# A change to a kernel

A Trainium2 kernel in raw Bass for eight cores. Each change is traced through the code before it is run; then its result is given, and at the end why.

## The inputs

From the reference program:

~~~python
kernel_name = 'mk_prb_d1_jaxref_4096_321ca8'
def setup_inputs(seed: int = 0):
    np.random.seed(seed)
    _w = jnp.asarray
    def _L0_attn_setup():
        import jax, jax.numpy as jnp
        import numpy as np
        H = 4096
        NH = 32
        QR = 1536
        KVR = 512
        RD = 64
        ND = 128
        VD = 128
        QK = RD + ND
        EPS = 1e-06
        THETA = 10000.0
        B, S = (2, 1024)
        def rmsnorm(x, w):
            norm = jnp.sqrt(jnp.sum(x * x, axis=-1, keepdims=True)) * x.shape[-1] ** (-0.5)
            return x / (norm + EPS) * w
        def rope_cos_sin(seq_len):
            inv_freq = 1.0 / THETA ** (jnp.arange(0, RD, 2, dtype=jnp.float32) / RD)
            t = jnp.arange(seq_len, dtype=jnp.float32)
            freqs = jnp.outer(t, inv_freq)
            emb = jnp.concatenate([freqs, freqs], -1)
            return (jnp.cos(emb), jnpp_cos_sin_dummy() if False else jnp.sin(emb))
        def rotate_half(x):
            x1, x2 = jnp.split(x, 2, axis=-1)
            return jnp.concatenate([-x2, x1], axis=-1)
        key = jax.random.key(seed)
        ks = jax.random.split(key, 8)
        sc = 0.02
        return {'hidden_states': jax.random.normal(ks[0], (B, S, H), jnp.float32), 'w_qa': jax.random.normal(ks[1], (H, QR), jnp.float32) * sc, 'g_qa': jnp.ones((QR,), jnp.float32), 'w_qb': jax.random.normal(ks[2], (QR, NH * QK), jnp.float32) * sc, 'w_kva': jax.random.normal(ks[3], (H, KVR + RD), jnp.float32) * sc, 'g_kva': jnp.ones((KVR,), jnp.float32), 'w_kvb': jax.random.normal(ks[4], (KVR, NH * (ND + VD)), jnp.float32) * sc, 'w_o': jax.random.normal(ks[5], (NH * VD, H), jnp.float32) * sc}
    _L0_attn_in = _L0_attn_setup()
    def _L0_ffn_setup():
        import jax, jax.numpy as jnp
        import numpy as np
        OUT, IN, RANK = (4096, 4096, 1024)
        B, T = (4, 4096)
        key = jax.random.key(seed)
        kx, ku, ks, kv = jax.random.split(key, 4)
        x = jax.random.normal(kx, (B, T, IN), dtype=jnp.float32)
        U = jax.random.normal(ku, (OUT, RANK), dtype=jnp.float32) / np.sqrt(OUT)
        S = jax.random.uniform(ks, (RANK,), dtype=jnp.float32, minval=0.1, maxval=10.0)
        S = jnp.sort(S)[::-1]
        V = jax.random.normal(kv, (IN, RANK), dtype=jnp.float32) / np.sqrt(IN)
        return {'x': x, 'U': U, 'S': S, 'V': V}
    _L0_ffn_in = _L0_ffn_setup()
    _d = {
        "L0_attn_hidden_states": _L0_attn_in["hidden_states"],
        "L0_attn_w_qa": _L0_attn_in["w_qa"],
        "L0_attn_g_qa": _L0_attn_in["g_qa"],
        "L0_attn_w_qb": _L0_attn_in["w_qb"],
        "L0_attn_w_kva": _L0_attn_in["w_kva"],
        "L0_attn_g_kva": _L0_attn_in["g_kva"],
        "L0_attn_w_kvb": _L0_attn_in["w_kvb"],
        "L0_attn_w_o": _L0_attn_in["w_o"],
        "L0_ffn_U": _L0_ffn_in["U"],
        "L0_ffn_S": _L0_ffn_in["S"],
        "L0_ffn_V": _L0_ffn_in["V"],
    }
    _x0 = _d["L0_attn_hidden_states"]
    _d["L0_attn_hidden_states"] = jax.random.normal(jax.random.fold_in(jax.random.key(seed), 1), (2, 4096, 4096), dtype=_x0.dtype)
    del _x0
    return _d
~~~

## The kernel

This version passes the check below. Parts that the changes do not touch are left out, as marked.

~~~python
import math
import numpy as np
from contextlib import ExitStack
import concourse.bass as bass
import concourse.mybir as mybir
from concourse.bass_utils import run_bass_kernel_spmd
F32 = mybir.dt.float32
BF16 = mybir.dt.bfloat16
AF = mybir.ActivationFunctionType
ALU = mybir.AluOpType
AX = mybir.AxisListType
D, QR, KVR, NH, RANK = 4096, 1536, 512, 32, 1024
TO, TB = 1024, 4096
RD, ND, VD = 64, 128, 128
DC, QRC, KVC, RC = D // 128, QR // 128, KVR // 128, RANK // 128
TSB, TSO, NQC, KS, NJ = TB // 128, TO // 128, TO // 512, TB // 128, D // 512
KVW, HW, KW = KVR + RD, ND + RD, ND + VD
# ... lines 18 to 45 stand in the diff
    cosq = din("cosq", (128, TO))
    sinq = din("sinq", (128, TO))
    out = nc.dram_tensor("out", [TO, D], F32, kind="ExternalOutput").ap()
    oT_st = nc.dram_tensor("oT_st", [NH, 128, TO], BF16, kind="Internal").ap()
    with ExitStack() as top:
        E = top.enter_context
        def sem(name):
            return E(nc.semaphore(name))
        def at(name, shape, dt, kb):
            return nc.alloc_sbuf_tensor_at(name, shape, dt, offset=16512 + int(kb * 1024))
# ... lines 56 to 59 left out
        ones_f32 = at("ones_f32", [128, 128], F32, 1.25)
        ident_f32 = at("ident_f32", [128, 128], F32, 1.75)
        const_vals = [EPS_LN, 0.0]
# ... lines 63 to 70 stand in the diff
        cosQ = at("cosQ", [128, TO], BF16, 34.53125)
        sinQ = at("sinQ", [128, TO], BF16, 36.53125)
        ropeP = at("ropeP", [128, TB // 2], BF16, 38.53125)
        q_cnT = at("q_cnT", [128, QRC * TO], BF16, 46.53125)
# ... lines 75 to 82 stand in the diff
        u = at("u", [128, KVP], F32, 82.8125)
        kvn_bf = [at(f"kvn_bf{j}", [128, KVR + 128], BF16, 85.125 + 1.25 * j) for j in range(2)]
        stat = at("stat", [128, 32], F32, 87.625)
# ... lines 86 to 97 stand in the diff
        knopeT = [at("knopeT0", [128, TB], BF16, 154.53125), at("knopeT1", [128, TB], BF16, 90.53125)]
        V1h = [at("V1h0", [128, TB], BF16, 162.53125), at("V1h1", [128, TB], BF16, 98.53125)]
        PT = [at(f"PT{i}", [128, 1024], BF16, 106.53125 + 2 * i) for i in range(4)]
        qnopeT = [at(f"qnopeT{i}", [128, TO], BF16, 114.53125 + 2 * i) for i in range(2)]
        qropeM = [at(f"qropeM{i}", [128, TO], BF16, 118.53125 + 2 * i) for i in range(2)]
        qr = at("qr", [128, TO], BF16, 122.53125)
# ... lines 104 to 119 left out
        oTq = at("oTq", [128, 12 * TO], BF16, 46.53125)
        oTk = at("oTk", [128, 16 * TO], BF16, 2.53125)
        oTc = at("oTc", [128, 2 * TO], BF16, 34.53125)
        wo_buf = [at("wo0", [128, NH * 512], BF16, 154.53125), at("wo1", [128, NH * 512], BF16, 90.53125)]
        uT = [at("uT0", [128, RC * 512], BF16, 186.53125), at("uT1", [128, RC * 512], BF16, 122.53125)]
        xres = [at(f"xres{i}", [128, 512], F32, 130.53125 + 2 * i) for i in range(2)]
# ... lines 126 to 138 stand in the diff
        s_sx, v_sx, v_sa = sem("s_sx"), sem("v_sx"), sem("v_sa")
        v_ssu, s_t1, v_d, v_rd, v_s, v_kvn = (sem(n) for n in ("v_ssu", "s_t1", "v_d", "v_rd", "v_s", "v_kvn"))
        v_krs, v_ro, v_kro, v_dg = sem("v_krs"), sem("v_ro"), sem("v_kro"), sem("v_dg")
        t_kcn, t_krp, s_kct, s_krp, v_cen = sem("t_kcn"), sem("t_krp"), sem("s_kct"), sem("s_krp"), sem("v_cen")
        v_km, v_kda, t_kr2, v_kr2 = sem("v_km"), sem("v_kda"), sem("t_kr2"), sem("v_kr2")
        d_wcol = [sem(f"d_wcol{i}") for i in range(4)]
        d_cq = sem("d_cq")
        t_q, s_sq, v_raw, t_ssq = sem("t_q"), sem("s_sq"), sem("v_raw"), sem("t_ssq")
        s_rt, v_ra, v_re, v_ri, v_rB = sem("s_rt"), sem("v_ra"), sem("v_re"), sem("v_ri"), sem("v_rB")
        t_h, v_h = sem("t_h"), sem("v_h")
        d_wqn = [sem(f"d_wqn{i}") for i in range(2)]
        d_wqr = [sem(f"d_wqr{i}") for i in range(2)]
        d_wkv = [sem(f"d_wkv{i}") for i in range(2)]
        t_k, s_k, s_ksq, t_ks = sem("t_k"), sem("s_k"), sem("s_ksq"), sem("t_ks")
        v_kx, v_kd, t_kb, v_kg = sem("v_kx"), sem("v_kd"), sem("t_kb"), sem("v_kg")
        t_qn, v_qn, v_qsn = sem("t_qn"), sem("v_qn"), sem("v_qsn")
        t_qr, v_qr, v_qsr, v_qc = sem("t_qr"), sem("v_qr"), sem("v_qsr"), sem("v_qc")
        t_pm, v_pm, v_rot = sem("t_pm"), sem("v_pm"), sem("v_rot")
        d_qra, d_qrb = sem("d_qra"), sem("d_qrb")
        t_qq, v_row = sem("t_qq"), sem("v_row")
        v_kk, v_qx, v_qd = sem("v_kk"), sem("v_qx"), sem("v_qd")
        t_v, s_v = sem("t_v"), sem("s_v")
        t_s, s_exp, t_av, v_add = sem("t_s"), sem("s_exp"), sem("t_av"), sem("v_add")
        v_ls, t_l, s_ln, s_rl, v_o = sem("v_ls"), sem("t_l"), sem("s_ln"), sem("s_rl"), sem("v_o")
        d_os = [sem(f"d_os{i}") for i in range(2)]
        d_ot = [sem(f"d_ot{i}") for i in range(8)]
        d_wo = [sem(f"d_wo{i}") for i in range(2)]
        d_wo0 = [sem(f"d_wo0_{i}") for i in range(4)]
        d_u = [sem(f"d_u{i}") for i in range(2)]
        d_xr = [sem(f"d_xr{i}") for i in range(2)]
        d_out = [sem(f"d_out{i}") for i in range(2)]
        t_out, v_out = sem("t_out"), sem("v_out")
        NST = 32
        def adds_done(g):
# ... lines 173 to 190 stand in the diff
            e.wait_ge(d_os[1], 16 * (n // 2))
        def store(e, n):
            j, tc, pb = n // TSO, n % TSO, n % 2
            e.wait_ge(v_out, n + 1)
# ... lines 195 to 206 stand in the diff
                    e.wait_ge(t_s, h * NST)
                    for r in (0, RD):
                        e.dma_start(out=qropeM[1][r:r + RD, :], in_=qrot[RD:2 * RD, :]).then_inc(d_qrb, 16)
                if h == 0:
                    for r in (0, RD):
                        e.dma_start(out=qropeM[1][r:r + RD, :], in_=qrot[RD:2 * RD, :]).then_inc(d_qrb, 16)
# ... lines 213 to 215 left out
                if t < NH and t % 2 == 0:
# ... lines 217 to 219 left out
                    for r in (0, RD):
                        e.dma_start(out=qropeM[0][r:r + RD, :], in_=qrot[0:RD, :]).then_inc(d_qra, 16)
# ... lines 222 to 247 left out
            store(e, NJ * TSO - 1)
            for pb in range(2):
# ... lines 250 to 275 stand in the diff
                            in_=w_kvb[:, t * KW:(t + 1) * KW].rearrange("(c p) m -> p c m", p=128)
                            ).then_inc(d_wkv[wb], 16)
                e.dma_start(out=wqn[wb][:].rearrange("p (c m) -> p c m", c=QRC),
                            in_=w_qb[:, t * HW:t * HW + ND].rearrange("(c p) m -> p c m", p=128)
                            ).then_inc(d_wqn[wb], 16)
            def rotary_weights(k):
                for v in range(2):
                    e.dma_start(out=wqr[k % 2][:].rearrange("p (c m) -> p c m", c=QRC)[:, :, v * 64:v * 64 + 64],
# ... lines 284 to 298 stand in the diff
                    e.wait_ge(t_ssq, NQU)
                    e.dma_start(out=cosQ[:], in_=cosq[:, :]).then_inc(d_cq, 16)
# ... lines 301 to 307 stand in the diff
                if t % 2 == 0:
                    k = t // 2
# ... lines 310 to 318 left out
            for j in range(1, NJ):
# ... lines 320 to 323 left out
                else:
                    e.wait_ge(t_out, (j - 1) * TSO)
                e.dma_start(out=wo_buf[wb][:], in_=w_o[j, :, :]).then_inc(d_wo[wb], 16)
                e.dma_start(out=uT[wb][:], in_=uT_in[j, :, :]).then_inc(d_u[wb], 16)
        def vector_program(e):
            e.memset(ones_bf[:], 1.0).then_inc(v_const, 1)
            e.memset(ones_f32[:], 1.0).then_inc(v_const, 1)
            e.memset(w_kva_bf[:].rearrange("p (c m) -> p c m", c=DC)[:, :, KVW:KVP], 1.0).then_inc(v_const, 1)
            for i, val in enumerate(const_vals):
                e.memset(const_sb[:, i:i + 1], val).then_inc(v_const, 1)
            e.memset(kvn_bf[0][:, KVW:], 0.0).then_inc(v_const, 1)
            e.memset(kvn_bf[1][:, KVR:KVW], 0.0).then_inc(v_const, 1)
            e.wait_ge(v_const, NCONST)
            def chain(it):
                S = 16 * (it % 2)
# ... lines 339 to 357 stand in the diff
                e.scalar_tensor_tensor(nv, nm, nm, sa, ALU.mult, ALU.subtract).then_inc(v_nv, 1)
                e.scalar_tensor_tensor(u[:].rearrange("p (b n) -> p b n", b=2),
                                       cwB[:].rearrange("p (b n) -> p b n", b=2), nm,
                                       kv[:].rearrange("p (b n) -> p b n", b=2)[:, :, 0:KVH],
                                       ALU.mult, ALU.add).then_inc(v_u, 1)
                e.wait_ge(v_u, it + 1)
                e.scalar_tensor_tensor(junk[:], u[:, 0:KVR], 1.0, u[:, 0:KVR], ALU.mult, ALU.mult,
                                       accum_out=ssu).then_inc(v_ssu, 1)
# ... lines 366 to 379 stand in the diff
                                       ).then_inc(v_ro, 1)
                e.wait_ge(s_t1, it + 1)
                e.tensor_scalar(d, t1, r, EPS_RMS, ALU.mult, ALU.add).then_inc(v_d, 1)
# ... lines 383 to 385 left out
                if it >= 2:
                    e.wait_ge(t_krp, it - 1)
                kr = kvn_bf[it % 2][:, KVR + RD * (it % 2):KVW + RD * (it % 2)]
                e.tensor_tensor(kr, ropa[:], ropb[:], ALU.add).then_inc(v_kro, 1)
                e.wait_ge(v_rd, it + 1)
# ... lines 391 to 444 stand in the diff
                    e.reduce_max(grow[:, 8:9], krp_ps[:, 128:256], axis=AX.X).then_inc(v_kr2, 1)
            e.wait_ge(v_kr2, 1)
            def rms(hf):
                c = slice(hf * 512, hf * 512 + 512)
                dev = mrB[:, TO + hf * 512:TO + hf * 512 + 512]
                e.wait_ge(s_rt, hf + 1)
                e.tensor_tensor(rstdB[:, c], rstdB[:, c], dev, ALU.mult).then_inc(v_ra, 1)
                e.wait_ge(v_ra, hf + 1)
                e.tensor_scalar(rstdB[:, c], rstdB[:, c], EPS_RMS, None, ALU.add).then_inc(v_re, 1)
                e.wait_ge(v_re, hf + 1)
                e.reciprocal(rstdB[:, c], rstdB[:, c]).then_inc(v_ri, 1)
                e.wait_ge(v_ri, hf + 1)
                e.tensor_tensor(rstdB[:, c], rstdB[:, c], dev, ALU.mult).then_inc(v_rB, 1)
            for n in range(RC * NQC):
                rc, hf = n // NQC, n % NQC
                e.wait_ge(t_h, n + 1)
                e.scalar_tensor_tensor(h1sT[:, rc * TO + hf * 512:rc * TO + hf * 512 + 512], qu_ps[n % 2][:],
                                       SvT[:, rc:rc + 1], mrB[:, TO + hf * 512:TO + hf * 512 + 512],
                                       ALU.mult, ALU.mult).then_inc(v_h, 1)
# ... lines 464 to 466 left out
            def row_sum(g):
                p, a = g % 16, acc[g // 16 % 2]
                e.wait_ge(s_exp, g + 1)
                if p == 1:
                    if g >= 32:
                        e.wait_ge(v_ls, g // 16 - 1)
                    e.tensor_tensor(a[:], PT[(g - 1) % 4][:], PT[g % 4][:], ALU.add).then_inc(v_add, 1)
                elif p > 1:
                    e.wait_ge(v_add, adds_done(g) - 1)
                    e.tensor_tensor(a[:], a[:], PT[g % 4][:], ALU.add).then_inc(v_add, 1)
                if p == 15:
# ... lines 478 to 481 left out
                    e.tensor_tensor(lsum[:], a[:, 0:512], a[:, 512:1024], ALU.add).then_inc(v_ls, 1)
# ... lines 483 to 490 left out
            for h in range(-1, NH):
                t = h + 1
                for i in range(NST):
# ... lines 494 to 497 left out
                    if t < NH:
# ... lines 499 to 519 left out
                        if i == 13 + 6 * (t % 2):
# ... lines 521 to 523 left out
                            e.tensor_tensor(qsqn[:], qnopeT[t % 2][:], qnopeT[t % 2][:], ALU.mult).then_inc(v_qsn, 1)
                        if t % 2 == 0:
                            if i == 18:
# ... lines 527 to 529 left out
                                e.tensor_tensor(qsqr[:], qr[:], qr[:], ALU.mult).then_inc(v_qsr, 1)
                            if i == 17:
# ... lines 532 to 534 left out
                                e.tensor_tensor(qcos[:], qr[:], cosQ[:], ALU.mult).then_inc(v_qc, 1)
                            if i == 22 or i == 24:
# ... lines 537 to 539 left out
                                e.tensor_tensor(qsin[:, c], av_ps[0][:], sinQ[:, c], ALU.mult).then_inc(v_pm, 1)
                            if i == 25:
# ... lines 542 to 546 left out
                                e.tensor_tensor(qrot[:], qcos[:], qsin[:], ALU.add).then_inc(v_rot, 1)
                        if i == 26:
                            e.wait_ge(t_qq, t + 1)
                            e.reduce_max(kmax[:, 1:2], av_ps[0][:, 0:8], axis=AX.X).then_inc(v_qx, 1)
# ... lines 551 to 553 left out
                        if i == 29:
                            e.wait_ge(t_kb, t + 1)
                            e.reduce_max(grow[:, 10:12], av_ps[0][:, 0:256].rearrange("p (a n) -> p a n", a=2),
                                         axis=AX.X).then_inc(v_kg, 1)
                            e.wait_ge(v_kg, t + 1)
                            e.tensor_tensor(grow[:, 12:13], grow[:, 10:11], grow[:, 11:12], ALU.add).then_inc(v_kk, 1)
                            e.wait_ge(v_kk, t + 1)
                            e.tensor_scalar(grow[:, t % 2:t % 2 + 1], grow[:, 12:13], grow[:, 8:9], -0.5 * SCALE,
                                            ALU.add, ALU.mult).then_inc(v_row, 1)
# ... lines 563 to 566 left out
            for n in range(NJ * TSO):
# ... lines 568 to 571 left out
                    e.wait_ge(d_out[pb], 16 * (n // 2))
                e.tensor_tensor(stage[pb][:], out_ps[n % 4], xres[pb][:], ALU.add).then_inc(v_out, 1)
# ... lines 574 to 603 stand in the diff
                    keys_out(it - 2)
                e.wait_ge(v_nv, it + 1)
                e.activation(stat[:, S + 3:S + 4], stat[:, S + 2:S + 3], AF.Sqrt, scale=-1.0, bias=EPS_LN
                             ).then_inc(s_sd, 1)
# ... lines 608 to 615 stand in the diff
                e.wait_ge(t_q, n + 1)
                if n >= 2:
                    e.wait_ge(t_ssq, n - 1)
                e.activation(qsq[n % 2][:], qu_ps[n % 2][:], AF.Square).then_inc(s_sq, 1)
            e.wait_ge(t_ssq, NQU)
            for hf in range(NQC):
                c = slice(hf * 512, hf * 512 + 512)
                e.activation(rstdB[:, c], ssq_ps[:, c], AF.Sqrt, scale=1.0 / QR).then_inc(s_rt, 1)
            def log_sums(f):
# ... lines 625 to 627 left out
                e.activation(lnl[:], f_ps[f % 2 == 0][:], AF.Ln).then_inc(s_ln, 1)
# ... lines 629 to 633 left out
            for h in range(-1, NH):
                t = h + 1
                for i in range(NST):
                    if i == 0 and 0 <= h:
                        e.wait_ge(t_v, h * 8 + 8)
                        e.activation(V1h[h % 2][:, 7 * 512:], f_ps[1][:], AF.Identity).then_inc(s_v, 1)
# ... lines 640 to 669 left out
                    if h >= 0:
# ... lines 671 to 677 left out
                        e.activation(PT[g % 4][:], s_ps[g % 2][:], AF.Exp, scale=SCALE,
                                     bias=grow[:, h % 2:h % 2 + 1]).then_inc(s_exp, 1)
            log_sums(2 * NH - 1)
            recip(2 * NH - 1)
# ... lines 682 to 698 stand in the diff
                k = kvn_bf[it % 2]
                e.wait_ge(v_kvn, it + 1)
# ... lines 701 to 707 stand in the diff
                i.then_inc(t_kcn, 1)
                if it >= 1:
# ... lines 710 to 750 stand in the diff
                qrc, hf = QUNITS[n]
                e.wait_ge(s_sq, n + 1)
                e.matmul(ssq_ps[:, hf * 512:hf * 512 + 512], ones_bf[:], qsq[n % 2][:], start=(qrc == 0),
# ... lines 754 to 773 stand in the diff
                    e.matmul(krp_ps[:, 128:256], ones_bf[:], kd_a[:], start=True, stop=True,
                             skip_group_check=True).then_inc(t_kr2, 1)
            for n in range(RC * NQC):
                rc, hf = n // NQC, n % NQC
                i = QRC + rc
# ... lines 779 to 783 left out
                unit(NQU + n, wcol[i % 4], hf).then_inc(t_h, 1)
                if n == 0:
                    squares(NQU - 1)
            e.wait_ge(v_u, TSB)
            e.wait_ge(s_kct, TSB)
            e.wait_ge(v_kr2, 1)
            e.wait_ge(s_rt, NQC)
# ... lines 791 to 834 left out
            for h in range(-1, NH):
                t = h + 1
                w = t % 2
                for i in range(NST):
                    if h >= 0 and i % 2 == 0:
                        scores(h * NST + i)
                    if t < NH:
# ... lines 842 to 887 left out
                        else:
# ... lines 889 to 898 left out
                            for slot in (2 * half, 2 * half + 1):
                                ts = n * 4 + slot
                                for c in range(KVC):
                                    m = e.matmul(f_ps[n % 2][:, slot * 128:(slot + 1) * 128],
# ... lines 903 to 905 left out
                                                 skip_group_check=True)
# ... lines 907 to 918 left out
                        if t % 2 == 0 and (i == 21 or i == 23):
# ... lines 920 to 925 left out
                            e.matmul(av_ps[0][:], perm2_bf[:], qr[:, n * 512:n * 512 + 512], start=True, stop=True,
                                     skip_group_check=True).then_inc(t_pm, 1)
                        if i == 25:
# ... lines 929 to 934 left out
                            for k in range(TSO):
                                c = slice(k * 128, k * 128 + 128)
                                e.matmul(av_ps[0][:, k:k + 1], qsqn[:, c], ones_bf[:, 0:1], start=True, stop=False,
                                         skip_group_check=True)
# ... lines 939 to 941 left out
                        if i == 28:
                            e.wait_ge(v_kd, t + 1)
                            e.wait_ge(v_qd, t + 1)
                            e.matmul(av_ps[0][:, 0:256], ones_bf[:], kdiag[:], start=True, stop=True,
                                     skip_group_check=True).then_inc(t_kb, 1)
# ... lines 947 to 1014 left out
def make_consts():
# ... lines 1016 to 1021 left out
    sel = np.zeros((128, 256), dtype=np.float32)
    sel[0:64, 0:128] = 1.0
    sel[64:128, 128:256] = 1.0
    return ident, perm2, sel
# ... lines 1026 to 1040 stand in the diff
def by_partition(w):
    return np.ascontiguousarray(w.reshape(-1, 128, w.shape[1]).transpose(1, 0, 2)).reshape(128, -1)
def column_blocks(w):
    return np.stack([by_partition(w[:, j * 512:(j + 1) * 512]) for j in range(NJ)])
def kernel(L0_attn_hidden_states, L0_attn_w_qa, L0_attn_g_qa, L0_attn_w_qb,
           L0_attn_w_kva, L0_attn_g_kva, L0_attn_w_kvb, L0_attn_w_o,
           L0_ffn_U, L0_ffn_S, L0_ffn_V):
    nc = build_program()
    cols = np.concatenate([np.asarray(L0_attn_w_qa, dtype=np.float32),
# ... lines 1050 to 1063 stand in the diff
    for core in range(8):
        b, jq = core // 4, core % 4
        in_maps.append(make_in_map(weights, x[b], jq * TO))
    res = run_bass_kernel_spmd(nc, in_maps, core_ids=list(range(8)))
    outp = np.empty((2, 4096, 4096), dtype=np.float32)
# ... lines 1069 to 1072 left out
~~~

## The check

Each version is built for the chip and then run in the instruction-level simulator with its race detector on. The run must end, and the outputs must be finite and agree with the reference within bounds. A version can fail by a data race, a semaphore race, a deadlock, NaN or inf, wrong values, a read of memory that it has not written, or a refusal by the build. The simulator fills memory that was never written with NaN and refuses most reads of bytes that still belong to an earlier tile.

## Change 1, to the kernel above

~~~diff
--- before.py
+++ after.py
@@ -18,28 +18,28 @@
 EPS_LN, EPS_RMS = 1e-5, 1e-6
 SCALE = (ND + RD) ** (-0.5)
 NW = QRC + RC
-NB, BT = TB // 256, 256
-NSLOT = 5
+NSTR = 3
+NSLOT = TSO + NSTR
+NP0 = 3
+WP, XP = 8, 4
 KVH = 290
 KVP = 2 * KVH
-T0 = TSB - TSO
 SC = 16
 def build_program():
     nc = bass.Bass("TRN2", target_bir_lowering=False)
     def din(name, shape):
         return nc.dram_tensor(name, list(shape), F32, kind="ExternalInput").ap()
-    xb = din("xb", (NB, 128, DC * BT))
+    xb = din("xb", (TSB, 128, DC * 128))
     x = din("x", (TO, D))
     wcols = din("wcols", (NW, 128, DC * 128))
-    g_qa = din("g_qa", (QR,))
+    gs = din("gs", (128, QRC + RC))
     w_qb = din("w_qb", (QR, NH * HW))
     w_kva = din("w_kva", (128, DC * KVW))
     g_kva = din("g_kva", (KVR,))
     w_kvb = din("w_kvb", (KVR, NH * KW))
     w_o = din("w_o", (NJ, 128, NH * 512))
     uT_in = din("uT", (NJ, 128, RC * 512))
-    Sv = din("Sv", (RANK,))
-    tabs = din("tabs", (NB, 128, 256))
+    tabs = din("tabs", (128, TSB * 128))
     ident = din("ident", (128, 128))
     perm2 = din("perm2", (128, 128))
     sel = din("sel", (128, 256))
@@ -63,8 +63,8 @@
         const_sb = at("const_sb", [128, 16], F32, 2.25)
         for i, val in enumerate(const_vals):
             nc.const_aps.register(F32, val, const_sb[:, i:i + 1])
-        g_qaT = at("g_qaT", [128, QRC], F32, 2.3125)
-        SvT = at("SvT", [128, RC], F32, 2.375)
+        gsT = at("gsT", [128, QRC + RC], F32, 2.3125)
+        g_qaT, SvT = gsT[:, 0:QRC], gsT[:, QRC:QRC + RC]
         krss = at("krss", [128, KS], F32, 2.40625)
         NCONST = len(const_vals) + 5
         k_cnT = at("k_cnT", [128, KVC * TB], BF16, 2.53125)
@@ -75,8 +75,8 @@
         rstdB = at("rstdB", [128, TO], F32, 70.53125)
         h1sT = at("h1sT", [128, RC * TO], BF16, 74.53125)
         grow = at("grow", [128, 16], F32, 207.75)
-        dgm = at("dgm", [128, 128], F32, 34.53125)
-        dgr = at("dgr", [128, 128], F32, 35.03125)
+        dgm = [at(f"dgm{i}", [128, 128], F32, 34.53125 + 2 * i) for i in range(2)]
+        dgr = [at(f"dgr{i}", [128, 128], F32, 35.03125 + 2 * i) for i in range(2)]
         junk = at("junk", [128, 512], BF16, 35.53125)
         qsq = [at("qsq0", [128, 512], BF16, 36.53125), at("qsq1", [128, 512], BF16, 37.53125)]
         w_kva_bf = at("w_kva_bf", [128, DC * KVP], BF16, 46.53125)
@@ -86,12 +86,12 @@
         ropa = at("ropa", [128, RD], F32, 87.75)
         ropb = at("ropb", [128, RD], F32, 88)
         kd_a = at("kd_a", [128, 128], BF16, 88.25)
-        X = at("X", [128, NSLOT * DC * BT], BF16, 90.53125)
-        tab = at("tab", [128, NB * 256], BF16, 170.53125)
-        wcol = [at(f"wcol{i}", [128, DC * 128], BF16, (154.53125, 162.53125, 178.53125, 186.53125)[i])
+        tab = k_cnT[:, (KVC - 1) * TB:KVC * TB]
+        X = at("X", [128, NSLOT * DC * 128], BF16, 90.53125)
+        sqx = [at(f"sqx{i}", [128, SC * 128], F32, 178.53125 + 8 * i) for i in range(2)]
+        wcol = [at(f"wcol{i}", [128, DC * 128], BF16, (178.53125, 186.53125, 154.53125, 162.53125)[i])
                 for i in range(4)]
-        sqx = [at(f"sqx{i}", [128, SC * 128], F32, 178.53125 + 8 * i) for i in range(2)]
-        sqs = [at(f"sqs{i}", [128, 128], F32, 88.5 + 0.5 * i) for i in range(2)]
+        sqs = [at(f"sqs{i}", [128, 128], F32, 88.5 + 0.5 * i) for i in range(3)]
         mrB = at("mrB", [128, 2 * TO], F32, 194.53125)
         g_kvaB = at("g_kvaB", [128, KVR], F32, 202.53125)
         cwB = at("cwB", [128, KVP], F32, 204.53125)
@@ -126,13 +126,15 @@
         stage = [at(f"stage{i}", [128, 512], F32, 134.53125 + 2 * i) for i in range(2)]
         s_ps = [E(nc.psum_tensor(f"sps{i}", [128, 1024], F32)) for i in range(2)]
         av_ps = [E(nc.psum_tensor(f"avps{i}", [128, 512], F32)) for i in range(2)]
-        f_ps = [E(nc.psum_tensor(f"fps{i}", [128, 512], F32)) for i in range(2)]
-        kv_ps, gr_ps, kcn_ps, krp_ps, qu_ps = s_ps, f_ps, av_ps[0], av_ps[1], f_ps
+        f_both = E(nc.psum_tensor("fps", [128, 1024], F32))
+        f_ps = [f_both[:, 0:512], f_both[:, 512:1024]]
+        kv_ps, kcn_ps, krp_ps, qu_ps = [s_ps[0], s_ps[1], f_both], av_ps[0], av_ps[1], f_ps
         ssq_ps = s_ps[0]
         out_ps = [s_ps[k // 2][:, (k % 2) * 512:(k % 2) * 512 + 512] for k in range(4)]
         v_const, d_const, d_c32 = sem("v_const"), sem("d_const"), sem("d_c32")
-        d_wk = [sem(f"d_wk{i}") for i in range(4)]
-        d_x0 = [sem(f"d_x0_{i}") for i in range(4)]
+        d_tab = [sem(f"d_tab{i}") for i in range(TSB // 8)]
+        d_wk = [sem(f"d_wk{i}") for i in range(WP)]
+        d_x0 = [sem(f"d_x0_{i}") for i in range(XP)]
         d_x = [sem(f"d_x{i}") for i in range(NSLOT)]
         t_kv, t_cw, v_cw = sem("t_kv"), sem("t_cw"), sem("v_cw")
         v_ssx, v_nm, v_nv, s_sd, v_r, v_u = (sem(n) for n in ("v_ssx", "v_nm", "v_nv", "s_sd", "v_r", "v_u"))
@@ -173,18 +175,19 @@
             return 15 * (g // 16) + max(g % 16, 1)
         def pairs(t):
             return t // 2 + 1
-        QUNITS = [(0, 0), (1, 0), (2, 0), (0, 1), (1, 1), (2, 1)]
-        QUNITS += [(c, hf) for c in range(3, QRC) for hf in range(NQC)]
+        QUNITS = [(c, hf) for c in range(QRC) for hf in range(NQC)]
         NQU = len(QUNITS)
         def chunk_done(e, i):
             if i < QRC:
                 e.wait_ge(t_q, QUNITS.index((i, 1)) + 1)
             else:
                 e.wait_ge(t_h, 2 * (i - QRC) + 2)
-        def xslot(b):
-            return (3 + b) % NSLOT
-        def block_landed(e, b):
-            e.wait_ge(d_x[xslot(b)], 32 * math.ceil(b / NSLOT))
+        def xslot(it):
+            return it if it < TSO else TSO + (it - TSO) % NSTR
+        def tile_landed(e, it):
+            e.wait_ge(d_x[xslot(it)], 16 if it < TSO else 16 * ((it - TSO) // NSTR + 1))
+        def table_landed(e, it):
+            e.wait_ge(d_tab[it // 8], 16)
         Xv = X[:].rearrange("p (s c n) -> p s c n", s=NSLOT, c=DC)
         def heads_stored(e, n):
             e.wait_ge(d_os[0], 16 * (n // 2))
@@ -195,12 +198,10 @@
             e.dma_start(out=out[tc * 128:(tc + 1) * 128, j * 512:(j + 1) * 512], in_=stage[pb][:]
                         ).then_inc(d_out[pb], 16)
         def sync_program(e):
+            e.wait_ge(d_wk[WP // 2], 16)
             e.dma_start(out=ident_f32[:], in_=ident[:, :]).then_inc(d_c32, 16)
             e.dma_start(out=g_kvaB[:], in_=g_kva[None, :].broadcast_to((128, KVR))).then_inc(d_c32, 16)
-            e.dma_start(out=g_qaT[:], in_=g_qa.rearrange("(c p) -> p c", p=128),
-                        allow_slow_non_contiguous=True).then_inc(d_c32, 16)
-            e.dma_start(out=SvT[:], in_=Sv.rearrange("(c p) -> p c", p=128),
-                        allow_slow_non_contiguous=True).then_inc(d_c32, 16)
+            e.dma_start(out=gsT[:], in_=gs[:, :]).then_inc(d_c32, 16)
             for h in range(-1, NH):
                 t = h + 1
                 if h >= 1 and h % 2 == 0:
@@ -250,26 +251,35 @@
                 e.wait_ge(d_out[pb], 16 * NJ * TSO // 2)
         def gpsimd_program(e):
             wk_dst = w_kva_bf[:].rearrange("p (c m) -> p c m", c=DC)
-            for k in range(4):
-                c = slice(8 * k, 8 * k + 8)
+            WC, XC = DC // WP, DC // XP
+            for k in range(WP):
+                if k % (WP // XP) == 0:
+                    j = k * XP // WP
+                    c = slice(XC * j, XC * j + XC)
+                    for it in range(NP0):
+                        e.dma_start(out=Xv[:, xslot(it), c, :],
+                                    in_=xb[it, :, XC * j * 128:(XC * j + XC) * 128].rearrange("p (c n) -> p c n", c=XC)
+                                    ).then_inc(d_x0[j], 16)
+                c = slice(WC * k, WC * k + WC)
                 e.dma_start(out=wk_dst[:, c, 0:KVW],
-                            in_=w_kva[:, 8 * k * KVW:(8 * k + 8) * KVW].rearrange("p (c m) -> p c m", c=8)
+                            in_=w_kva[:, WC * k * KVW:(WC * k + WC) * KVW].rearrange("p (c m) -> p c m", c=WC)
                             ).then_inc(d_wk[k], 16)
-                e.dma_start(out=Xv[:, xslot(0), c, :],
-                            in_=xb[0, :, 8 * k * BT:(8 * k + 8) * BT].rearrange("p (c n) -> p c n", c=8)
-                            ).then_inc(d_x0[k], 16)
-                if k == 0:
+            def tables(g):
+                c = slice(g * 8 * 128, (g + 1) * 8 * 128)
+                e.dma_start(out=tab[:, c], in_=tabs[:, c]).then_inc(d_tab[g], 16)
+            tables(0)
+            for it in range(NP0, TSB):
+                s = xslot(it)
+                if it >= TSO + NSTR:
+                    e.wait_ge(t_kv, it - NSTR + 1)
+                e.dma_start(out=Xv[:, s, :, :], in_=xb[it, :, :].rearrange("p (c n) -> p c n", c=DC)
+                            ).then_inc(d_x[s], 16)
+                if it == NP0:
                     e.dma_start(out=ident_bf[:], in_=ident[:, :]).then_inc(d_const, 16)
                     e.dma_start(out=perm2_bf[:], in_=perm2[:, :]).then_inc(d_const, 16)
                     e.dma_start(out=sel_bf[:], in_=sel[:, :]).then_inc(d_const, 16)
-                    e.dma_start(out=tab[:, 0:256], in_=tabs[0, :, :]).then_inc(d_const, 16)
-            for b in range(1, NB):
-                s = xslot(b)
-                if b >= NSLOT:
-                    e.wait_ge(t_kv, 2 * (b - NSLOT) + 2)
-                e.dma_start(out=Xv[:, s, :, :], in_=xb[b, :, :].rearrange("p (c n) -> p c n", c=DC)
-                            ).then_inc(d_x[s], 16)
-                e.dma_start(out=tab[:, b * 256:b * 256 + 256], in_=tabs[b, :, :]).then_inc(d_x[s], 16)
+                if it in (6, 8, 10):
+                    tables(it // 2 - 2)
             def attention_weights(t):
                 wb = t % 2
                 e.dma_start(out=wkvb[wb][:].rearrange("p (c m) -> p c m", c=KVC),
@@ -284,15 +294,15 @@
                                 in_=w_qb[:, (2 * k + v) * HW + ND:(2 * k + v) * HW + HW].rearrange("(c p) m -> p c m", p=128)
                                 ).then_inc(d_wqr[k % 2], 16)
             for i in range(NW):
-                if i == 0:
-                    e.wait_ge(t_kv, 24)
-                if i == 2:
-                    e.wait_ge(v_sx, TSB)
+                if i < 2:
+                    e.wait_ge(v_sx, TSB - 1 + i)
+                elif i < 4:
+                    e.wait_ge(t_kv, TSB - 4 + i)
                 if i >= 4:
                     chunk_done(e, i - 4)
                 e.dma_start(out=wcol[i % 4][:], in_=wcols[i, :, :]).then_inc(d_wcol[i % 4], 16)
                 if i == 8:
-                    e.wait_ge(v_kro, TSB)
+                    e.wait_ge(t_kv, TSB)
                     attention_weights(0)
                     rotary_weights(0)
                 if i == 18:
@@ -301,7 +311,7 @@
                     e.dma_start(out=sinQ[:], in_=sinq[:, :]).then_inc(d_cq, 16)
             for t in range(1, NH):
                 if t == 1:
-                    chunk_done(e, 18)
+                    chunk_done(e, 16)
                 else:
                     e.wait_ge(t_v, (t - 1) * 8)
                 attention_weights(t)
@@ -339,19 +349,19 @@
                 nm, ssx, nv, sd, r = (stat[:, S + k:S + k + 1] for k in range(5))
                 ssu, t1, d, rd, s = (stat[:, S + k:S + k + 1] for k in range(5, 10))
                 sa = stat[:, S + 11:S + 12]
-                t = (it + 8) % TSB
-                cos = tab[:, it * 128:it * 128 + RD]
-                sin = tab[:, it * 128 + RD:it * 128 + 2 * RD]
-                kv = kv_ps[it % 2]
+                q = it * 128
+                cos = tab[:, q:q + RD]
+                sin = tab[:, q + RD:q + 2 * RD]
+                kv = kv_ps[it % 3]
                 e.wait_ge(t_kv, it + 1)
                 if it >= 1:
                     e.wait_ge(v_krs, it)
-                e.scalar_tensor_tensor(junk[:, 0:128], gr_ps[it % 2][:, 0:128], 1.0 / D, ident_f32[:],
+                e.scalar_tensor_tensor(junk[:, 0:128], kv[:, KVH:KVH + 128], 1.0 / D, ident_f32[:],
                                        ALU.mult, ALU.mult, accum_out=ssx).then_inc(v_ssx, 1)
                 e.tensor_scalar(nm, kv[:, 512 + KVW - KVH:512 + KVW - KVH + 1], -1.0 / D, None, ALU.mult
                                 ).then_inc(v_nm, 1)
                 e.wait_ge(v_ssx, it + 1)
-                e.scalar_tensor_tensor(sa, gr_ps[it % 2][:, 128:129], 1.0 / D, ssx, ALU.mult, ALU.add
+                e.scalar_tensor_tensor(sa, kv[:, KVH + 128:KVH + 129], 1.0 / D, ssx, ALU.mult, ALU.add
                                        ).then_inc(v_sa, 1)
                 e.wait_ge(v_sa, it + 1)
                 e.wait_ge(v_nm, it + 1)
@@ -366,14 +376,12 @@
                 e.wait_ge(s_sd, it + 1)
                 e.reciprocal(r, sd).then_inc(v_r, 1)
                 e.wait_ge(v_r, it + 1)
-                if it >= T0:
-                    if it > T0:
-                        e.wait_ge(t_krp, it)
-                    e.tensor_scalar(dgm[:], ident_f32[:], nm, None, ALU.mult)
-                    e.tensor_scalar(dgr[:], ident_f32[:], r, None, ALU.mult).then_inc(v_dg, 1)
-                if it % 2 == 0 and it >= 2:
-                    b = it // 2
-                    block_landed(e, b)
+                if it < TSO:
+                    if it >= 2:
+                        e.wait_ge(t_krp, it - 1)
+                    e.tensor_scalar(dgm[it % 2][:], ident_f32[:], nm, None, ALU.mult)
+                    e.tensor_scalar(dgr[it % 2][:], ident_f32[:], r, None, ALU.mult).then_inc(v_dg, 1)
+                table_landed(e, it)
                 e.scalar_tensor_tensor(ropa[:], u[:, KVR:KVW], r, cos, ALU.mult, ALU.mult)
                 e.scalar_tensor_tensor(ropb[:, 0:32], u[:, KVR + 32:KVW], r, sin[:, 0:32], ALU.mult, ALU.mult)
                 e.scalar_tensor_tensor(ropb[:, 32:64], u[:, KVR:KVR + 32], r, sin[:, 32:64], ALU.mult, ALU.mult
@@ -391,54 +399,43 @@
                 e.tensor_tensor(s, r, rd, ALU.mult).then_inc(v_s, 1)
                 e.wait_ge(v_kro, it + 1)
                 e.scalar_tensor_tensor(junk[:, 0:RD], kr, 1.0, kr, ALU.mult, ALU.mult,
-                                       accum_out=krss[:, t:t + 1]).then_inc(v_krs, 1)
+                                       accum_out=krss[:, it:it + 1]).then_inc(v_krs, 1)
                 e.wait_ge(v_s, it + 1)
                 e.scalar_tensor_tensor(kvn_bf[it % 2][:, 0:KVR], u[:, 0:KVR], s, g_kvaB[:], ALU.mult, ALU.mult
                                        ).then_inc(v_kvn, 1)
             def square_sums(it):
                 e.wait_ge(s_sx, it + 1)
-                if it >= 2:
-                    e.wait_ge(t_kv, it - 1)
-                e.tensor_reduce(sqs[it % 2][:], sqx[it % 2][:].rearrange("p (c n) -> p n c", c=SC), AX.X, ALU.add
+                if it >= 3:
+                    e.wait_ge(t_kv, it - 2)
+                e.tensor_reduce(sqs[it % 3][:], sqx[it % 2][:].rearrange("p (n c) -> p n c", c=SC), AX.X, ALU.add
                                 ).then_inc(v_sx, 1)
-            def centre(k, part):
-                e.wait_ge(s_krp, T0 + 2 * k + 2)
-                c = slice(part * DC // 2, (part + 1) * DC // 2)
-                e.tensor_tensor(Xv[:, k, c, :], Xv[:, k, c, :],
-                                mrB[:, k * BT:(k + 1) * BT][:, None, :].broadcast_to((128, DC // 2, BT)),
+            def centre(k):
+                e.wait_ge(s_krp, k + 1)
+                e.tensor_tensor(Xv[:, k, :, :], Xv[:, k, :, :],
+                                mrB[:, k * 128:(k + 1) * 128][:, None, :].broadcast_to((128, DC, 128)),
                                 ALU.add).then_inc(v_cen, 1)
-            square_sums(0)
-            square_sums(1)
-            e.wait_ge(d_c32, 64)
-            e.wait_ge(d_const, 64)
+            for it in range(NP0):
+                square_sums(it)
+            e.wait_ge(d_c32, 48)
             e.wait_ge(t_cw, 1)
             e.tensor_copy(cwB[:, 0:KVH], kcn_ps[:, 0:KVH]).then_inc(v_cw, 1)
             e.tensor_copy(cwB[:, KVH:KVP], krp_ps[:, 0:KVH]).then_inc(v_cw, 1)
             e.wait_ge(v_cw, 2)
             for it in range(TSB):
                 chain(it)
-                if it + 2 < TSB:
-                    square_sums(it + 2)
-                if it == T0 + 3:
-                    centre(0, 0)
-                    centre(0, 1)
-                if it == T0 + 5:
-                    centre(1, 0)
-                    centre(1, 1)
-                if it == T0 + 6:
-                    centre(2, 0)
-            centre(2, 1)
+                if it + NP0 < TSB:
+                    square_sums(it + NP0)
+                if it >= TSO and it % 2 == 0 and it < 3 * TSO:
+                    centre((it - TSO) // 2)
             for n, (qrc, hf) in enumerate(QUNITS):
                 e.wait_ge(s_sq, n + 1)
                 e.tensor_scalar(q_cnT[:, qrc * TO + hf * 512:qrc * TO + hf * 512 + 512], qu_ps[n % 2][:],
                                 g_qaT[:, qrc:qrc + 1], None, ALU.mult).then_inc(v_raw, 1)
-                if n == 0:
-                    centre(3, 0)
-                    centre(3, 1)
                 if n == 4:
                     e.wait_ge(v_krs, TSB)
                     e.reduce_max(stat[:, 10:11], krss[:], axis=AX.X).then_inc(v_km, 1)
                     e.wait_ge(v_km, 1)
+                    e.wait_ge(d_const, 48)
                     e.tensor_scalar(kd_a[:], ident_bf[:], stat[:, 10:11], None, ALU.mult).then_inc(v_kda, 1)
                 if n == 8:
                     e.wait_ge(t_kr2, 1)
@@ -574,30 +571,29 @@
         def scalar_program(e):
             e.wait_ge(v_const, NCONST)
             def keys_out(it):
-                t = (it + 8) % TSB
+                t = it
                 e.wait_ge(t_kcn, it + 1)
                 e.activation(k_cnT[:].rearrange("p (c n) -> p c n", c=KVC)[:, :, t * 128:(t + 1) * 128],
                              kcn_ps[:].rearrange("p (c n) -> p c n", c=KVC), AF.Identity).then_inc(s_kct, 1)
                 e.wait_ge(t_krp, it + 1)
                 r = slice(RD * (it % 2), RD * (it % 2) + RD)
                 i = e.activation(ropeP[r, t // 2 * 128:t // 2 * 128 + 128], krp_ps[r, 0:128], AF.Identity)
-                if it >= T0:
+                if it < TSO:
                     i = e.activation(mrB[:].rearrange("p (b n) -> p b n", b=2)[:, :, t * 128:(t + 1) * 128],
                                      krp_ps[:, 128:384].rearrange("p (b n) -> p b n", b=2), AF.Identity)
                 i.then_inc(s_krp, 1)
             def squares(it):
-                b = it // 2
-                if b == 0:
-                    e.wait_ge(d_x0[0], 16)
-                    e.wait_ge(d_x0[1], 16)
+                if it < NP0:
+                    for k in range(SC * XP // DC):
+                        e.wait_ge(d_x0[k], 16 * NP0)
                 else:
-                    block_landed(e, b)
+                    tile_landed(e, it)
                 if it >= 2:
                     e.wait_ge(v_sx, it - 1)
-                e.activation(sqx[it % 2][:].rearrange("p (c n) -> p c n", c=SC),
-                             Xv[:, xslot(b), 0:SC, it % 2 * 128:it % 2 * 128 + 128], AF.Square).then_inc(s_sx, 1)
-            squares(0)
-            squares(1)
+                e.activation(sqx[it % 2][:].rearrange("p (n c) -> p c n", c=SC), Xv[:, xslot(it), 0:SC, :],
+                             AF.Square).then_inc(s_sx, 1)
+            for it in range(NP0):
+                squares(it)
             for it in range(TSB):
                 S = 16 * (it % 2)
                 if it >= 2:
@@ -608,8 +604,8 @@
                 e.wait_ge(v_ssu, it + 1)
                 e.activation(stat[:, S + 6:S + 7], stat[:, S + 5:S + 6], AF.Sqrt, scale=1.0 / KVR
                              ).then_inc(s_t1, 1)
-                if it + 2 < TSB:
-                    squares(it + 2)
+                if it + NP0 < TSB:
+                    squares(it + NP0)
             keys_out(TSB - 2)
             keys_out(TSB - 1)
             for n in range(NQU):
@@ -682,17 +678,17 @@
         def tensor_program(e):
             e.wait_ge(v_const, NCONST)
             def project(it, c):
-                b, i2 = it // 2, it % 2
-                xs = Xv[:, xslot(b), c, i2 * 128:i2 * 128 + 128]
+                kv = kv_ps[it % 3]
+                xs = Xv[:, xslot(it), c, :]
                 w = c * KVP
                 first, last = c == 0, c == DC - 1
-                e.matmul(kv_ps[i2][:, 0:KVH], xs, w_kva_bf[:, w:w + KVH], start=first, stop=last)
-                i = e.matmul(kv_ps[i2][:, 512:512 + KVH], xs, w_kva_bf[:, w + KVH:w + KVP], start=first, stop=last)
+                e.matmul(kv[:, 0:KVH], xs, w_kva_bf[:, w:w + KVH], start=first, stop=last, skip_group_check=True)
+                i = e.matmul(kv[:, 512:512 + KVH], xs, w_kva_bf[:, w + KVH:w + KVP], start=first, stop=last)
                 if c >= SC:
-                    i = e.matmul(gr_ps[i2][:, 0:128], xs, xs, start=(c == SC), stop=last)
+                    i = e.matmul(kv[:, KVH:KVH + 128], xs, xs, start=False, stop=last, skip_group_check=True)
                 if last:
                     e.wait_ge(v_sx, it + 1)
-                    i = e.matmul(gr_ps[i2][:, 128:129], sqs[i2][:], ones_f32[:, 0:1], start=True, stop=True,
+                    i = e.matmul(kv[:, KVH + 128:KVH + 129], sqs[it % 3][:], ones_f32[:, 0:1], start=False, stop=True,
                                  skip_group_check=True)
                 return i
             def to_keys(it):
@@ -701,7 +697,7 @@
                 if it >= 1:
                     e.wait_ge(s_kct, it)
                 else:
-                    e.wait_ge(d_const, 64)
+                    e.wait_ge(d_const, 48)
                 for c in range(KVC):
                     i = e.matmul(kcn_ps[:, c * 128:(c + 1) * 128], k[:, c * 128:(c + 1) * 128], ident_bf[:],
                                  start=(c == 0), stop=(c == KVC - 1), skip_group_check=True)
@@ -710,41 +706,44 @@
                     e.wait_ge(s_krp, it)
                 i = e.matmul(krp_ps[:, 0:128], k[:, KVR:KVR + 128], ident_bf[:], start=True, stop=True,
                              skip_group_check=True)
-                if it >= T0:
-                    e.wait_ge(v_dg, it - T0 + 1)
-                    e.matmul(krp_ps[:, 128:256], ones_f32[:], dgm[:], start=True, stop=True, skip_group_check=True)
-                    i = e.matmul(krp_ps[:, 256:384], ones_f32[:], dgr[:], start=True, stop=True,
+                if it < TSO:
+                    e.wait_ge(v_dg, it + 1)
+                    e.matmul(krp_ps[:, 128:256], ones_f32[:], dgm[it % 2][:], start=True, stop=True,
+                             skip_group_check=True)
+                    i = e.matmul(krp_ps[:, 256:384], ones_f32[:], dgr[it % 2][:], start=True, stop=True,
                                  skip_group_check=True)
                 i.then_inc(t_krp, 1)
-            for k in range(4):
+            for k in range(WP):
+                if k % (WP // XP) == 0:
+                    e.wait_ge(d_x0[k * XP // WP], 16 * NP0)
                 e.wait_ge(d_wk[k], 16)
-                e.wait_ge(d_x0[k], 16)
-                for c in range(8 * k, 8 * k + 8):
-                    for it in range(2):
-                        i = project(it, c)
-                        if c == DC - 1:
-                            i.then_inc(t_kv, 1)
+                chunks = range(k * DC // WP, (k + 1) * DC // WP)
+                for c in chunks:
                     w = c * KVP
                     e.matmul(kcn_ps[:, 0:KVH], ones_bf[:], w_kva_bf[:, w:w + KVH],
                              start=(c == 0), stop=(c == DC - 1))
                     i = e.matmul(krp_ps[:, 0:KVH], ones_bf[:], w_kva_bf[:, w + KVH:w + KVP],
                                  start=(c == 0), stop=(c == DC - 1))
-            i.then_inc(t_cw, 1)
-            for it in range(2, TSB):
-                b = it // 2
-                if it % 2 == 0:
-                    block_landed(e, b)
-                e.wait_ge(v_u, it - 1)
+                if k == WP - 1:
+                    i.then_inc(t_cw, 1)
+                for it in range(NP0):
+                    for c in chunks:
+                        i = project(it, c)
+                    if k == WP - 1:
+                        i.then_inc(t_kv, 1)
+            for it in range(NP0, TSB):
+                tile_landed(e, it)
+                e.wait_ge(v_u, it - NP0 + 1)
                 for c in range(DC):
-                    if c == DC // 2:
-                        to_keys(it - 2)
+                    if c == 8 and it == NP0 + 1:
+                        to_keys(1)
+                    if c == 24:
+                        to_keys(0 if it == NP0 else it - 2)
                     i = project(it, c)
                 i.then_inc(t_kv, 1)
             def unit(n, w, hf):
                 for c in range(DC):
-                    if n == 0 and c == 8:
-                        to_keys(TSB - 2)
-                    i = e.matmul(qu_ps[n % 2][:], w[:, c * 128:(c + 1) * 128], Xv[:, 2 * hf:2 * hf + 2, c, :],
+                    i = e.matmul(qu_ps[n % 2][:], w[:, c * 128:(c + 1) * 128], Xv[:, 4 * hf:4 * hf + 4, c, :],
                                  start=(c == 0), stop=(c == DC - 1), skip_group_check=True)
                 return i
             def squares(n):
@@ -754,20 +753,19 @@
                          stop=(qrc == QRC - 1), skip_group_check=True).then_inc(t_ssq, 1)
             for n, (qrc, hf) in enumerate(QUNITS):
                 e.wait_ge(d_wcol[qrc % 4], 16 * (qrc // 4 + 1))
-                if n < 2:
-                    e.wait_ge(v_sa, TSB - 1 + n)
-                else:
+                if n >= 2:
                     e.wait_ge(v_raw, n - 1)
                 if n == 0:
-                    e.wait_ge(v_cen, 4)
-                if n == QUNITS.index((0, 1)):
-                    e.wait_ge(v_cen, 8)
+                    e.wait_ge(v_u, TSB - 2)
+                    e.wait_ge(v_cen, TSO)
                 unit(n, wcol[qrc % 4], hf).then_inc(t_q, 1)
                 if n == 0:
-                    to_keys(TSB - 1)
+                    to_keys(TSB - 2)
                     e.wait_ge(v_u, TSB - 1)
                 else:
                     squares(n - 1)
+                if n == 1:
+                    to_keys(TSB - 1)
                 if n == 6:
                     e.wait_ge(v_kda, 1)
                     e.wait_ge(s_krp, TSB)
@@ -1026,15 +1024,15 @@
 def make_in_map(weights, x_full, r):
     cos, sin = make_tables()
     ident, perm2, sel = make_consts()
-    order = (np.arange(TB) + TO + r) % TB
-    own = order[TB - TO:]
-    xo = x_full[order].reshape(NB, BT, DC, 128).transpose(0, 3, 2, 1)
+    order = (np.arange(TB) + r) % TB
+    own = order[0:TO]
+    xo = x_full[order].reshape(TSB, 128, DC, 128).transpose(0, 3, 2, 1)
     sgn = np.concatenate([-sin[:, 0:32], sin[:, 32:64]], axis=1)
     tab = np.concatenate([cos, sgn], axis=1)[order]
     m = dict(weights)
-    m.update(xb=np.ascontiguousarray(xo).reshape(NB, 128, DC * BT),
+    m.update(xb=np.ascontiguousarray(xo).reshape(TSB, 128, DC * 128),
              x=np.ascontiguousarray(x_full[own]),
-             tabs=np.ascontiguousarray(tab.reshape(NB, 2, 128, 128).transpose(0, 2, 1, 3)).reshape(NB, 128, 256),
+             tabs=np.ascontiguousarray(tab.reshape(TSB, 128, 128).transpose(1, 0, 2)).reshape(128, TSB * 128),
              cosq=np.tile(cos[own].T, (2, 1)), sinq=np.tile(sin[own].T, (2, 1)),
              ident=ident, perm2=perm2, sel=sel)
     return m
@@ -1050,14 +1048,14 @@
                            np.asarray(L0_ffn_V, dtype=np.float32)], axis=1)
     weights = {
         "wcols": np.stack([by_partition(cols[:, i * 128:(i + 1) * 128]) for i in range(NW)]),
-        "g_qa": np.ascontiguousarray(L0_attn_g_qa, dtype=np.float32),
         "w_qb": np.ascontiguousarray(L0_attn_w_qb, dtype=np.float32),
         "w_kva": by_partition(np.asarray(L0_attn_w_kva, dtype=np.float32)),
         "g_kva": np.ascontiguousarray(L0_attn_g_kva, dtype=np.float32),
         "w_kvb": np.ascontiguousarray(L0_attn_w_kvb, dtype=np.float32),
         "w_o": column_blocks(np.asarray(L0_attn_w_o, dtype=np.float32)),
         "uT": column_blocks(np.asarray(L0_ffn_U, dtype=np.float32).T),
-        "Sv": np.ascontiguousarray(L0_ffn_S, dtype=np.float32),
+        "gs": np.ascontiguousarray(np.concatenate([np.asarray(L0_attn_g_qa, dtype=np.float32).reshape(QRC, 128),
+                                                   np.asarray(L0_ffn_S, dtype=np.float32).reshape(RC, 128)]).T),
     }
     x = np.asarray(L0_attn_hidden_states, dtype=np.float32)
     in_maps = []
~~~

### Trace

1. Hunks in order.
   - Constants: `NSTR=3`, `NSLOT=11`, `NP0=3`, `WP,XP=8,4`. `xb`, `tabs` and `gs` are reshaped.
   - SBUF: `gsT` holds both vectors; `dgm`/`dgr` are doubled; `tab` becomes the last quarter of `k_cnT`; `X` has 11 slots; `wcol` is permuted; `sqs` has three buffers.
   - PSUM: `f_both` spans two banks. `kv_ps` has three entries, and the Gram columns move to columns 290:419 of the kv bank.
   - Semaphores: `d_tab`, `d_wk` x8, `d_x0` x4, `d_x` x11. `QUNITS` order is plain.
   - Helpers and sync: `xslot`, `tile_landed`, `table_landed`; three constant loads.
   - gpsimd: prologue, streaming, tables, `wcol` waits, `chunk_done(e, 16)`.
   - Vector: `chain`, `square_sums`, `centre`, with d_const waited later.
   - Scalar: `keys_out`, `squares`.
   - Tensor: `project`, `to_keys`, prologue, stream, and the q-unit loop with new positions of `to_keys`.
   - Host: `order`, `xo`, `tabs`, `gs`.

2. SBUF offsets in KiB. A slot is 32·128·2 = 8192 B, so `X` runs 90.53125 to 178.53125, exactly where `sqx0` begins; `sqx1` ends at 194.53125, where `mrB` begins. `sqs` occupies 88.5 to 90.0. `gsT` is 80 B from 2368 to 2448, and `krss` begins at 2464. `dgm[1]`/`dgr[1]` cover 36.53125 to 37.53125, the bytes of `qsq0`; their last reader is `to_keys(7)`, long before the q units write `qsq0`. No clash.

3. Does the `tab` alias lose table data? `keys_out(it)` writes columns `it*128` of quarter 3 after `t_kcn >= it+1`. `to_keys(it)` waits `v_kvn >= it+1`, which follows `v_kro` of the same tile and so follows the table reads. Tile 24's group is loaded by `tables(3)` at it=10, and `table_landed` waits for it. Each table is dead when its bytes are overwritten.

4. PSUM bits. `kv[:, 0:KVH]` with start at c=0 clears the bits of the whole 2 KiB bank. The Gram matmul at c=16 has `start=False` on columns 290:418, whose bits are clear, so it overwrites and later ones add. Column 418 is written once. The Trainium skill's page on PSUM gives this rule: without first_mm, clear bits overwrite and set bits accumulate. The values hold.

5. Reuse of `kv_ps[it%3]`. Tile 3 waits `v_u >= 1`, tile 31 waits `v_u >= 29`; each covers tile it-3. The first q unit writes `f_both`, last used by tile 29, and waits `v_u >= 30`. `ssq_ps` is s_ps[0], last used by tile 30, and `v_u >= 31` is waited before `squares(0)`. Closed.

6. X streaming. Tile 11 goes to slot 8 and waits `t_kv >= 9`, so tile 8 is finished. Its scalar read is covered too, because `project` waits `v_sx >= 9` before that t_kv. `tile_landed(11)` wants 32 and `tile_landed(8)` wants 16. `wcol2` overlays slot 8 (last tile 29) and waits t_kv 30; `wcol3` overlays slot 9 (tile 30) and waits 31. `wcol0`/`wcol1` wait v_sx 31 and 32. These match. The addresses of `wkvb` and `wqn` are left out, so `chunk_done(e, 16)` cannot be fully checked.

7. Early pipeline order. Prologue: `d_x0[j]` reaches 48 for three loads, and the scalar waits on groups 0 and 1, which hold chunks 0 to 15. Tile 3 calls `to_keys(0)` at c=24. Tile 4 calls `to_keys(1)` at c=8 and `to_keys(2)` at c=24. `to_keys(2)` needs `s_kct >= 2`, from `keys_out(1)` in scalar iteration 3. Before that, `squares(5)` needs `v_sx >= 4`, supplied after chain(0). `chain(2)` waits `t_krp >= 1`, supplied in tile 3. No cycle there.

8. Middle trip, tile 20. `to_keys(18)` needs v_kvn 19 and s_kct 18; chain(18) waits t_kv 19 and t_krp 17, both earlier on the PE. `centre` runs at it=8,10,...,22 for k=0..7, each waiting `s_krp >= k+1`; it totals `v_cen` 8 = TSO. Good.

9. Drain of the key pipeline. Tile 31, the last projection, issues `to_keys(29)`. Counting t_kcn increments by then: tiles 0 to 29 give 30. At n=0, `unit(0)` increments t_q, then `to_keys(TSB - 2)` raises t_kcn to 31. It needs v_kvn 31 and s_kct 30. `keys_out(29)` runs at scalar iteration 31, which is reachable, so n=0 completes along with `v_u >= 31`.

10. Now n=1 on the tensor queue. After `unit(1)` the else branch runs first: `squares(n - 1)` is `squares(0)`, whose first line is `e.wait_ge(s_sq, n + 1)`, that is s_sq >= 1. Only after it comes `if n == 1: to_keys(TSB - 1)`. Is s_sq >= 1 available without `to_keys(31)`?

11. The only printed increment of `s_sq` is the scalar `AF.Square` in `for n in range(NQU)`. In scalar program order that loop follows `keys_out(TSB - 2)` and `keys_out(TSB - 1)`. `keys_out(31)` begins with `e.wait_ge(t_kcn, it + 1)`, that is t_kcn >= 32. t_kcn stands at 31, and the 32nd increment is in `to_keys(31)`, which sits behind `squares(0)` on the tensor queue.

12. Can either side slip past? A wait holds its own engine's instruction stream. The Trainium skill's page on the tensor engine has matmuls stay in program order, with only weight loads pulled ahead. The scalar queue is strict FIFO. The old code issued `to_keys(TSB - 1)` at n=0, before any `squares`; moving it behind `squares(0)` closes the ring: tensor waits s_sq 1, scalar waits t_kcn 32. Vector then stops too: at its n=0 it waits `s_sq >= 1`. Nothing else increments either semaphore in the printed lines.

13. Remaining places. `d_const` is now 3 x 16 = 48, waited before `ident_bf` is read at n=4 and in `to_keys(0)`. `d_c32` is 48. On the host, `order` starts at r and own rows are the first 1024, so key tile t equals it; `gs` transposes to [128, 20] with column c holding elements c*128+p. All consistent.

14. Weighing. Steps 2 to 8 and 13 show no earlier race or bad value, and the item that step 6 leaves open (the weight buffers for t=1) comes after the q units. The ring of steps 10 and 11 holds on every schedule and is met at the second q unit. The forecast is a deadlock between the tensor and scalar engines.

Verdict before the run: it deadlocks (chance of passing: 3 in 100).

### Result

The version deadlocked.

~~~text
DeadlockException: Deadlock detected!
simulate(): machine quiescent with 5 timeline(s) still parked — deadlock:
  Core 0: PE waits for ACT, ACT waits for PE.
  Core 0: PE is stuck at I-16293 (EventSemaphore, just before kernel.py:752): s_sq (Sem167) is 0 and must be >= 1. ACT I-7152 (Activation, kernel.py:615) would add 1, but comes 5 instructions after I-7147, where ACT is stuck; 23 more instructions would add to it.
  Core 0: ACT is stuck at I-7147 (EventSemaphore, just before kernel.py:576): t_kcn (Sem152) is 31 and must be >= 32. PE I-16300 (Matmult, kernel.py:702) would add 1, but comes 7 instructions after I-16293, where PE is stuck.
  Core 0: PL is stuck at I-684 (EventSemaphore, just before kernel.py:303): t_q (Sem166) is 2 and must be >= 4. PE I-16336 (Matmult, kernel.py:746) would add 1, but comes 43 instructions after I-16293, where PE is stuck; 21 more instructions would add to it.
  Core 0: DVE is stuck at I-2055 (EventSemaphore, just before kernel.py:432): s_sq (Sem167) is 0 and must be >= 1. ACT I-7152 (Activation, kernel.py:615) would add 1, but comes 5 instructions after I-7147, where ACT is stuck; 23 more instructions would add to it.
  Core 0: SP is stuck at I-141 (EventSemaphore, just before kernel.py:222): v_rot (Sem200) is 0 and must be >= 1. DVE I-2185 (TensorTensor, kernel.py:544) would add 1, but comes 130 instructions after I-2055, where DVE is stuck; 15 more instructions would add to it.
~~~

## Trying a fix

Steps 10 and 11 found this ring. PE waits for s_sq 1 (it is 0) in `squares(0)`, with the `to_keys(31)` matmul 7 instructions behind; ACT waits for t_kcn 32 (it is 31). A repair must issue `to_keys(TSB - 1)` before `squares(0)`, here still after `unit(1)`.

~~~diff
--- before.py
+++ after.py
@@ -764,7 +764,7 @@
                     e.wait_ge(v_u, TSB - 1)
                 else:
+                    if n == 1:
+                        to_keys(TSB - 1)
                     squares(n - 1)
-                if n == 1:
-                    to_keys(TSB - 1)
                 if n == 6:
                     e.wait_ge(v_kda, 1)
~~~

At n=1 `to_keys(31)` needs v_kvn 32 from `chain(31)` and s_kct and s_krp 31 from `keys_out(30)`; none needs s_sq. It gives t_kcn 32, so ACT passes `keys_out(31)` and raises s_sq. Every count and buffer stays. The risk is a later fault that the deadlock hid, such as a race over the permuted `wcol` buffers and the left-out weight addresses; the replaced wait `chunk_done(e, 16)` matches `wcol0` now lying at 178.53125, so that risk looks small. Chance of passing: 88 in 100.

The patched version passed the check.

The run confirms that the ring is gone and that no later race or wrong value shows in the simulator; the patched version was not run on a chip. The patch cures the fault. It keeps `to_keys(TSB - 1)` after `unit(1)`, and gives up only having `squares(0)` ahead of it. The sentence that a repair must issue `to_keys(TSB - 1)` before `squares(0)` is too strong: by the code, running `keys_out(TSB - 1)` after the first `Square` on the scalar side would also break the ring, but no run tested that.

## Why change 1 failed

The deciding rule, from the code, is that two in-order programs deadlock when each waits for an increment that the other issues only behind its own unsatisfied wait. Before the change the tensor program issued `to_keys(TSB - 1)` at n=0, ahead of every `squares`, so `keys_out(TSB - 1)` could finish before any `s_sq` was needed. A chip would hang too: the Trainium skill's page on debugging hangs lists an unsatisfiable set of semaphore waits as a cause.

The trace in hindsight. The forecast of a deadlock was right, and steps 10 and 11 decided it. One detail of step 10 is wrong without effect: `e.wait_ge(s_sq, n + 1)` is the first wait of `squares`, not its first line, which is `qrc, hf = QUNITS[n]`. Step 9's count of `t_kcn`, 30 after tile 31 and 31 after n=0, holds, and step 12's stopped vector wait also appears. The first run reached the second q unit, which agrees in the simulator with step 7, where no earlier cycle was found. Step 6 left `chunk_done(e, 16)` open because the weight buffer addresses are left out; the deadlock came before that wait, and the patched version's pass covers it only in the simulator.

To carry over. When a step that increments a semaphore is moved behind a wait on its own engine, write down the order of waits and increments around it on each engine concerned, and check that the wait can be satisfied without the increment that was moved behind it.
